# A change to a kernel

A Trainium2 kernel in Tile for eight cores. Each change is traced through the code before it is run; then its result is given, and at the end why.

## The inputs

From the reference program:

~~~python
kernel_name = 'mk_xattn_ffn_d1_seqx_r4_d457e2'
~~~

The reference program's inputs, by name, type and shape, before any split over the cores:

~~~text
x: bfloat16 [4, 512, 512]
ctx_1024: bfloat16 [4, 512, 256]
L0_xattn_Wq: bfloat16 [128, 256]
L0_xattn_bq: bfloat16 [128]
L0_xattn_Wk: bfloat16 [128, 256]
L0_xattn_bk: bfloat16 [128]
L0_ffn_gate_w: bfloat16 [8, 512]
L0_ffn_w_gate: bfloat16 [8, 512, 352]
L0_ffn_w_up: bfloat16 [8, 512, 352]
L0_ffn_w_down: bfloat16 [8, 352, 512]
L0_ffn_sw_gate: bfloat16 [512, 1408]
L0_ffn_sw_up: bfloat16 [512, 1408]
L0_ffn_sw_down: bfloat16 [1408, 512]
L0_ffn_shared_gate_w: bfloat16 [512, 1]
~~~

## The kernel

This version passes the check below.

~~~python
import concourse.bass as bass
import concourse.tile as tile
from concourse import mybir
from concourse.masks import make_identity, make_upper_triangular
from concourse.libnrt import PhysicalAddress
from concourse.replica_groups import get_dma_mask_from_physical, logical_to_physical_core_id
BF = mybir.dt.bfloat16
F32 = mybir.dt.float32
I32 = mybir.dt.int32
ACT = mybir.ActivationFunctionType
ALU = mybir.AluOpType
AX = mybir.AxisListType
ET = mybir.EngineType
CAP = 52
def input_shard_spec():
    ab = ("core_a", "core_b")
    return {
        "x": (ab, "hbm", None),
        "ctx_1024": (ab, None, None),
    }
def kernel(tc, ins, outs):
    nc = tc.nc
    E, I, H, IS, L = 8, 352, 512, 1408, 256
    C = CAP
    x, ctx = ins["x"], ins["ctx_1024"]
    out = outs[0]
    ICH = [(0, 128), (128, 128), (256, 96)]
    with (
        tc.sbuf_pool(name="const", bufs=1) as cp,
        tc.sbuf_pool(name="wts", bufs=1) as wp,
        tc.sbuf_pool(name="work", bufs=2) as kp,
        tc.psum_pool(name="ps", bufs=2) as ps,
        tc.psum_pool(name="psb", bufs=4) as psb,
        tc.psum_pool(name="pso", bufs=1) as pso,
    ):
        ctx_sb = cp.tile([128, 4, 256], BF, name="ctx_sb")
        wqk = cp.tile([128, 2, 256], BF, name="wqk")
        x_sb = cp.tile([128, 2, H], BF, name="x_sb")
        bqk = cp.tile([128, 2], BF, name="bqk")
        gw_sb = cp.tile([9, H], BF, name="gw_sb")
        swg = wp.tile([128, 4, IS], BF, name="swg")
        swu = wp.tile([128, 4, IS], BF, name="swu")
        swd = wp.tile([128, 11, H], BF, name="swd")
        wg = wp.tile([128, E, 4, I], BF, name="wg")
        wu = wp.tile([128, E, 4, I], BF, name="wu")
        wd = wp.tile([128, E, 3, H], BF, name="wd")
        ident = cp.tile([128, 128], BF, name="ident")
        tri = cp.tile([128, 128], BF, name="tri")
        iota = cp.tile([128, E, 64], BF, name="iota")
        ones = cp.tile([128, 1], BF, name="ones")
        bqk_f = cp.tile([128, 2], F32, name="bqk_f")
        nhalf = cp.tile([128, 2], F32, name="nhalf")
        phalf = cp.tile([128, 2], F32, name="phalf")
        scr = cp.tile([128, 1], F32, name="scr")
        wz = cp.tile([128, 128], BF, name="wz")
        ctxT = cp.tile([128, 2, 512], BF, name="ctxT")
        wT = cp.tile([128, 4, 128], BF, name="wT")
        kT = cp.tile([128, 512], BF, name="kT")
        qT = cp.tile([128, 512], BF, name="qT")
        xT = [cp.tile([128, 4, 128], BF, name=f"xT{t}") for t in range(2)]
        dgx = [[cp.tile([128, 128], BF, name=f"dgx{t}{i}") for i in range(2)] for t in range(2)]
        aT = [cp.tile([128, 4, 128], BF, name=f"aT{j}") for j in range(4)]
        x2 = [cp.tile([128, H], F32, name=f"x2_{t}") for t in range(2)]
        x2n = [cp.tile([128, H], BF, name=f"x2n{t}") for t in range(2)]
        x2T = cp.tile([128, 4, L], BF, name="x2T")
        gwT = cp.tile([128, 4, 9], BF, name="gwT")
        selh = [cp.tile([128, 9], BF, name=f"selh{t}") for t in range(2)]
        comb = [cp.tile([128, 9, 1], F32, name=f"comb{t}") for t in range(2)]
        cov = [cp.tile([128, E], BF, name=f"cov{t}") for t in range(2)]
        flag = cp.tile([1, 1 + E], I32, name="flag")
        P = [cp.tile([128, E, 64], BF, name=f"P{t}") for t in range(2)]
        Pw = [cp.tile([128, 4, 2, 64], BF, name=f"Pw{t}") for t in range(2)]
        PT = [cp.tile([128, 4, 128], BF, name=f"PT{t}") for t in range(2)]
        xg = [cp.tile([128, E * 2 * C], BF, name=f"xg{k}") for k in range(4)]
        hT = cp.tile([128, E, 3, 2, 64], BF, name="hT")
        Y = [[cp.tile([128, H], BF, name=f"Y{t}_{q}") for q in range(4)] for t in range(2)]
        hs = [cp.tile([128, L], BF, name=f"hs{c}") for c in range(11)]
        u = [cp.tile([128, H], F32, name=f"u{t}") for t in range(2)]
        pieces = [(0, 0, 256), (0, 256, H), (1, 0, 256), (1, 256, H)]
        y = [cp.tile([128, c1 - c0], BF, name=f"y{i}") for i, (t, c0, c1) in enumerate(pieces)]
        recv = [cp.tile([128, 7, c1 - c0], BF, name=f"recv{i}") for i, (t, c0, c1) in enumerate(pieces)]
        def tps(srcs, rows=128, pool=None, name="p_b"):
            if pool is None:
                pt = ps.tile([128, len(srcs), 128], BF, name="pt", tag="tp")
            else:
                pt = pool.tile([128, len(srcs), 128], BF, name=name)
            for i, s in enumerate(srcs):
                nc.tensor.transpose(pt[:, i, :rows], s, ident[:rows, :rows])
            return pt[:, :, :rows]
        def warm(n, pool):
            w = ps.tile([128, 128], F32, name="pt", tag="tp") if pool is ps else pool.tile([128, 128], F32, name="acc0")
            for _ in range(n):
                nc.tensor.matmul(w[:], wz[:], wz[:], start=True, stop=True)
        with tc.manual_schedule(engines={ET.PE, ET.DVE, ET.Activation, ET.Pool, ET.SP}):
            nc.sync.dma_start(out=ctx_sb[:], in_=ctx[0].rearrange("(j p) c -> p j c", p=128))
            nc.sync.dma_start(out=wqk[:, 0, :], in_=ins["L0_xattn_Wq"][:, :])
            nc.sync.dma_start(out=wqk[:, 1, :], in_=ins["L0_xattn_Wk"][:, :])
            nc.sync.dma_start(out=x_sb[:], in_=x[0].rearrange("(t p) h -> p t h", p=128))
            nc.sync.dma_start(out=bqk[:, 0:1], in_=ins["L0_xattn_bq"].rearrange("(p o) -> p o", o=1))
            nc.sync.dma_start(out=bqk[:, 1:2], in_=ins["L0_xattn_bk"].rearrange("(p o) -> p o", o=1))
            nc.sync.dma_start(out=gw_sb[0:8, :], in_=ins["L0_ffn_gate_w"][:, :])
            nc.sync.dma_start(out=gw_sb[8:9, :], in_=ins["L0_ffn_shared_gate_w"].rearrange("h o -> o h"))
            sg_v = ins["L0_ffn_sw_gate"].rearrange("(k p) i -> p k i", p=128)
            su_v = ins["L0_ffn_sw_up"].rearrange("(k p) i -> p k i", p=128)
            for c0, c1 in ((0, 640), (640, IS)):
                nc.sync.dma_start(out=swg[:, :, c0:c1], in_=sg_v[:, :, c0:c1])
                nc.sync.dma_start(out=swu[:, :, c0:c1], in_=su_v[:, :, c0:c1])
            for e in range(E):
                nc.sync.dma_start(out=wg[:, e], in_=ins["L0_ffn_w_gate"][e].rearrange("(k p) i -> p k i", p=128))
                nc.sync.dma_start(out=wu[:, e], in_=ins["L0_ffn_w_up"][e].rearrange("(k p) i -> p k i", p=128))
                nc.sync.dma_start(out=wd[:, e, 0:2, :], in_=ins["L0_ffn_w_down"][e, 0:256].rearrange("(k p) h -> p k h", p=128))
                nc.sync.dma_start(out=wd[0:96, e, 2, :], in_=ins["L0_ffn_w_down"][e, 256:352])
            nc.sync.dma_start(out=swd[:], in_=ins["L0_ffn_sw_down"].rearrange("(k p) h -> p k h", p=128))
            nc.vector.memset(wz[:], 0.0)
            make_identity(nc, ident[:])
            nc.gpsimd.memset(nhalf[:], -0.5)
            nc.vector.memset(phalf[:], 0.5)
            nc.vector.memset(scr[:], 0.0)
            nc.vector.memset(ones[:], 1.0)
            for t in range(2):
                nc.vector.memset(selh[t][:, 8:9], 0.5)
            nc.scalar.activation(scr[:], scr[:], ACT.Exp)
            make_upper_triangular(nc, tri[:], val=2.0, diag=False)
            nc.gpsimd.iota(iota[:], pattern=[[0, E], [1, 64]], base=-256, channel_multiplier=0,
                           allow_small_or_imprecise_dtypes=True)
            nc.gpsimd.memset(iota[:, :, C:64], 1024.0)
            nc.gpsimd.memset(hT[:], 0.0)
            warm(22, pso)
            def ctx_t(h):
                return tps([ctx_sb[:, j, c * 128:(c + 1) * 128] for c in range(2) for j in (2 * h, 2 * h + 1)])
            def ctx_out(h, copy, p):
                copy(ctxT[:, :, h * 256:h * 256 + 256].rearrange("p c (j q) -> p c j q", j=2), p.rearrange("p (c j) q -> p c j q", c=2))
            def w_t(w):
                p = tps([wqk[:, w, c * 128:(c + 1) * 128] for c in range(2)], pool=psb)
                nc.vector.tensor_copy(wT[:, 2 * w:2 * w + 2, :], p)
            ctx_out(0, nc.scalar.copy, ctx_t(0))
            w_t(1)
            ctx_out(1, nc.vector.tensor_copy, ctx_t(1))
            w_t(0)
            sm = kp.tile([128, 2], F32, name="sm")
            sqo = kp.tile([128, 512], BF, name="sqo")
            nc.scalar.activation(sqo[:], x_sb[:, 0, :], ACT.Identity, accum_out=sm[:, 0:1])
            nc.scalar.activation(sqo[:], x_sb[:, 0, :], ACT.Square, accum_out=sm[:, 1:2])
            nc.vector.tensor_copy(bqk_f[:], bqk[:])
            pk = psb.tile([128, 512], F32, name="p_b")
            pq0 = psb.tile([128, 512], F32, name="p_b")
            pq = psb.tile([128, 512], F32, name="p_b")
            for h in range(2):
                hsl = slice(h * 256, h * 256 + 256)
                for c in range(2):
                    nc.tensor.matmul(pk[:, hsl], wT[:, 2 + c, :], ctxT[:, c, hsl], start=(c == 0), stop=(c == 1))
            for p, lo, hi in ((pq0, 0, 128), (pq, 128, 512)):
                for c in range(2):
                    nc.tensor.matmul(p[:, lo:hi], wT[:, c, :], ctxT[:, c, lo:hi], start=(c == 0), stop=(c == 1))
            nc.scalar.activation(kT[:], pk[:], ACT.Identity, bias=bqk_f[:, 1:2])
            mv1 = [kp.tile([128, 2], F32, name=f"mva{t}") for t in range(2)]
            ve1 = kp.tile([128, 2], F32, name="ve1")
            sd1 = kp.tile([128, 2], F32, name="sd1")
            rs1 = kp.tile([128, 2], F32, name="rs1")
            sdh = kp.tile([128, 2], BF, name="sdh")
            sdl = kp.tile([128, 2], F32, name="sdl")
            nm1 = kp.tile([128, 2], F32, name="nm1")
            sta = kp.tile([128, 6], F32, name="sta")
            nc.vector.tensor_scalar_mul(nm1[:, 0:1], sm[:, 0:1], -1.0 / H)
            nc.vector.tensor_scalar_mul(mv1[0][:, 0:1], sm[:, 0:1], 1.0 / H)
            nc.vector.tensor_scalar(mv1[0][:, 1:2], sm[:, 1:2], 1.0 / H, 1e-5, ALU.mult, ALU.add)
            nc.vector.tensor_scalar_add(qT[:, 0:128], pq0[:, 0:128], bqk_f[:, 0:1])
            nc.vector.scalar_tensor_tensor(ve1[:, 0:1], mv1[0][:, 0:1], nm1[:, 0:1], mv1[0][:, 1:2], ALU.mult, ALU.add)
            nc.vector.bn_stats(sta[:], x_sb[:, 1, :])
            def std1(t):
                ts = slice(t, t + 1)
                nc.gpsimd.tensor_tensor(sd1[:, ts], ve1[:, ts], phalf[:, 0:1], ALU.pow)
                nc.gpsimd.tensor_copy(sdh[:, ts], sd1[:, ts])
                nc.gpsimd.tensor_sub(sdl[:, ts], sd1[:, ts], sdh[:, ts])
                nc.gpsimd.tensor_scalar_mul(dgx[t][0][:], ident[:], sd1[:, ts])
                nc.gpsimd.tensor_scalar_mul(dgx[t][1][:], ident[:], sdl[:, ts])
            std1(0)
            pxT = [tps([x_sb[:, t, k * 128:(k + 1) * 128] for k in range(4)], pool=(None, pso)[t], name="acc1") for t in range(2)]
            nc.scalar.activation(qT[:, 128:512], pq[:, 128:512], ACT.Identity, bias=bqk_f[:, 0:1])
            nc.scalar.copy(xT[0][:], pxT[0])
            sc = []
            for j in range(4):
                p = psb.tile([128, 512], F32, name="p_b")
                nc.tensor.matmul(p[:], qT[:, j * 128:(j + 1) * 128], kT[:], start=True, stop=True)
                sc.append(p)
            pg = tps([gw_sb[:, k * 128:(k + 1) * 128] for k in range(4)], rows=9)
            ex = [kp.tile([128, 512], BF, name=f"ex{j}") for j in range(4)]
            zs = [kp.tile([128, 1], F32, name=f"z{j}") for j in range(4)]
            dgs = [kp.tile([128, 128], BF, name=f"dg{j}") for j in range(4)]
            nms = [kp.tile([128, 1], F32, name=f"nm{j}") for j in range(4)]
            def rowmax(j):
                nc.vector.reduce_max(nms[j][:], sc[j][:], axis=AX.X, negate=True)
                nc.scalar.activation(ex[j][:], sc[j][:], ACT.Exp, bias=nms[j][:], accum_out=zs[j][:])
            rz = [kp.tile([128, 1], F32, name=f"rz{j}") for j in range(4)]
            def recip(j):
                nc.vector.reciprocal(rz[j][:], zs[j][:])
            def diag(j):
                nc.vector.tensor_scalar_mul(dgs[j][:], ident[:], rz[j][:])
            pa = [None] * 4
            def a_t(j):
                if j == 3:
                    pa[3] = [pa3a, pa3b]
                    ph = pa[3]
                else:
                    pa[j] = ps.tile([128, 4, 128], F32, name="pt", tag="tp") if j else pa0
                    ph = [pa[j][:, 0:2, :], pa[j][:, 2:4, :]]
                for k in range(4):
                    nc.tensor.matmul(ph[k // 2][:, k % 2, :], ex[j][:, k * 128:(k + 1) * 128], dgs[j][:], start=True, stop=True)
            pa0 = psb.tile([128, 4, 128], F32, name="p_b")
            pa3a = psb.tile([128, 2, 128], F32, name="p_b")
            at01 = psb.tile([128, 2, 128], F32, name="p_b")
            pa3b = psb.tile([128, 2, 128], F32, name="p_b")
            at = [[None, None], [None, None]]
            def fl(t, h):
                return at[t][h][:].rearrange("p j q -> p (j q)")
            def at_x(t, h, pool):
                at[t][h] = at01 if (t, h) == (0, 1) else pool.tile([128, 2, 128], F32, name=f"acc{t}" if pool is pso else "p_b")
                for i in range(2):
                    nc.tensor.matmul(fl(t, h), dgx[t][i][:], x_sb[:, t, h * 256:h * 256 + 256], start=(i == 0), stop=False)
            def attn(j, t):
                for k in range(4):
                    nc.tensor.matmul(at[t][j // 2][:, j % 2, :], xT[t][:, k, :], aT[j][:, k, :], start=False, stop=(j % 2 == 1 and k == 3))
            sts = [kp.tile([128, 2, 6], F32, name=f"stb{t}") for t in range(2)]
            mvb = kp.tile([128, 2, 2], F32, name="mvb")
            ve5 = kp.tile([128, 2], F32, name="ve5")
            veb = kp.tile([128, 2], F32, name="veb")
            rsb = kp.tile([128, 2], F32, name="rsb")
            nmr = kp.tile([128, 2], F32, name="nmr")
            def x2_stats(t, h):
                nc.vector.bn_stats(sts[t][:, h, :], fl(t, h))
            def x2_copy(t, h):
                nc.scalar.activation(x2[t][:, h * 256:h * 256 + 256], fl(t, h), ACT.Identity,
                                     bias=nm1[:, t:t + 1], scale=rs1[:, t:t + 1])
            def x2_rstd(t):
                nc.vector.bn_aggr(mvb[:, t, :], sts[t][:])
                nc.gpsimd.tensor_tensor(veb[:, t:t + 1], mvb[:, t, 1:2], ve5[:, t:t + 1], ALU.add)
                nc.gpsimd.tensor_tensor(rsb[:, t:t + 1], veb[:, t:t + 1], nhalf[:, 0:1], ALU.pow)
            rowmax(0)
            nc.vector.bn_aggr(mv1[1][:], sta[:])
            rowmax(1)
            nc.vector.tensor_scalar_add(ve1[:, 1:2], mv1[1][:, 1:2], 1e-5)
            rowmax(2)
            std1(1)
            nc.gpsimd.tensor_tensor(rs1[:], ve1[:], nhalf[:], ALU.pow)
            rowmax(3)
            recip(0)
            recip(1)
            at_x(0, 0, pso)
            at_x(0, 1, psb)
            nc.vector.tensor_copy(gwT[:], pg)
            diag(0)
            a_t(0)
            diag(1)
            a_t(1)
            recip(2)
            diag(2)
            a_t(2)
            recip(3)
            nc.scalar.copy(aT[0][:], pa[0][:])
            diag(3)
            a_t(3)
            attn(0, 0)
            nc.vector.tensor_copy(aT[1][:], pa[1][:])
            nc.scalar.copy(aT[2][:], pa[2][:])
            nc.vector.tensor_copy(aT[3][:, 2:4, :], pa[3][1][:])
            nc.scalar.copy(aT[3][:, 0:2, :], pa[3][0][:])
            nc.scalar.activation(scr[:], scr[:], ACT.Silu)
            nc.vector.tensor_copy(xT[1][:], pxT[1])
            for j in range(1, 4):
                attn(j, 0)
            at_x(1, 0, pso)
            at_x(1, 1, psb)
            for j in range(4):
                attn(j, 1)
            x2c = [kp.tile([128, H], BF, name=f"x2c{t}") for t in range(2)]
            dg2 = [kp.tile([128, 128], BF, name=f"dgr{t}") for t in range(2)]
            def x2_scale(t):
                nc.vector.tensor_scalar_mul(dg2[t][:], ident[:], rsb[:, t:t + 1])
            def x2_neg(t):
                nc.vector.tensor_scalar_mul(nmr[:, t:t + 1], mvb[:, t, 0:1], -1.0)
            def x2_cent(t, h):
                nc.scalar.activation(x2c[t][:, h * 256:h * 256 + 256], fl(t, h), ACT.Identity, bias=nmr[:, t:t + 1])
            x2_stats(0, 0)
            nc.vector.tensor_scalar_mul(ve5[:], ve1[:], 1e-5)
            x2_stats(0, 1)
            x2_rstd(0)
            x2_neg(0)
            for t in range(2):
                nc.vector.scalar_tensor_tensor(nm1[:, t:t + 1], mv1[t][:, 0:1], -1.0, rs1[:, t:t + 1], ALU.mult, ALU.mult)
            x2_cent(0, 0)
            x2_cent(0, 1)
            x2_copy(0, 1)
            x2_stats(1, 0)
            x2_scale(0)
            x2_stats(1, 1)
            x2_rstd(1)
            x2_neg(1)
            warm(4, ps)
            def gu_sh(c, p, t0, t1):
                for w, W in enumerate((swg, swu)):
                    for k in range(4):
                        nc.tensor.matmul(p[:, w, t0:t1], W[:, k, c * 128:(c + 1) * 128], x2T[:, k, t0:t1],
                                         start=(k == 0), stop=(k == 3))
            def act_sh(c, p):
                s = kp.tile([128, L], BF, name="s_g", bufs=4)
                nc.scalar.activation(s[:], p[:, 0, :], ACT.Silu)
                nc.vector.tensor_mul(hs[c][:], s[:], p[:, 1, :])
            thp, m8s = [], []
            def router_a(t):
                p = ps.tile([128, 9], F32, name="pt", tag="tp")
                for k in range(4):
                    nc.tensor.matmul(p[:], x2T[:, k, t * 128:(t + 1) * 128], gwT[:, k, :], start=(k == 0), stop=(k == 3))
                m8 = kp.tile([128, 8], F32, name=f"m8{t}")
                nc.vector.max(m8[:], p[:, 0:8])
                nc.vector.tensor_scalar(selh[t][:, 0:8], p[:, 0:8], m8[:, 1:2], 0.5, ALU.is_ge, ALU.mult)
                nb = kp.tile([128, 1], F32, name=f"nb{t}")
                nc.vector.tensor_scalar(nb[:], m8[:, 0:1], m8[:, 1:2], -0.5, ALU.add, ALU.mult)
                th = kp.tile([128, 9], F32, name=f"th{t}")
                nc.scalar.activation(th[:, 0:8], p[:, 0:8], ACT.Tanh, bias=nb[:])
                nc.scalar.activation(th[:, 8:9], p[:, 8:9], ACT.Tanh, scale=0.5)
                thp.append(th)
            def router_b(t):
                pos = ps.tile([128, E], F32, name="pt", tag="tp")
                nc.tensor.matmul(pos[:], tri[:], selh[t][:, 0:8], start=True, stop=True)
                pm = kp.tile([128, E, 1], BF, name=f"pm{t}")
                nc.vector.scalar_tensor_tensor(pm[:, :, 0], selh[t][:, 0:8], -512.0, pos[:], ALU.mult, ALU.add)
                nc.vector.tensor_tensor(P[t][:], iota[:], pm[:].broadcast_to([128, E, 64]), ALU.is_equal)
                nc.vector.scalar_tensor_tensor(comb[t][:, :, 0], thp[t][:], 1.0, selh[t][:], ALU.add, ALU.mult)
                nc.vector.scalar_tensor_tensor(cov[t][:], pos[:], C - 0.5, comb[t][:, 0:8, 0], ALU.is_ge, ALU.mult)
            pc = [psb.tile([128, 2, L], F32, name="p_b") for _ in range(3)]
            def x2_t(t):
                for h in range(2):
                    p = ps.tile([128, 2, 128], F32, name="pt", tag="tp")
                    for k in range(2):
                        nc.tensor.matmul(p[:, k, :], x2c[t][:, (2 * h + k) * 128:(2 * h + k + 1) * 128], dg2[t][:], start=True, stop=True)
                    (nc.scalar.copy if h else nc.vector.tensor_copy)(x2T[:, 2 * h:2 * h + 2, t * 128:(t + 1) * 128], p[:])
            x2_t(0)
            nc.vector.tensor_scalar(x2c[1][:, 0:256], fl(1, 0), mvb[:, 1, 0:1], None, ALU.subtract)
            x2_cent(1, 1)
            x2_copy(1, 1)
            x2_scale(1)
            router_a(0)
            gu_sh(0, pc[0], 0, 128)
            gu_sh(1, pc[1], 0, 128)
            x2_t(1)
            gu_sh(2, pc[2], 0, 128)
            router_a(1)
            for t in range(2):
                nc.gpsimd.tensor_scalar_mul(x2n[t][:], x2c[t][:], rsb[:, t:t + 1])
            gu_sh(0, pc[0], 128, L)
            act_sh(0, pc[0])
            gu_sh(1, pc[1], 128, L)
            act_sh(1, pc[1])
            router_b(0)
            gu_sh(2, pc[2], 128, L)
            act_sh(2, pc[2])
            def shared_gu(c):
                p = psb.tile([128, 2, L], F32, name="p_b")
                gu_sh(c, p, 0, L)
                act_sh(c, p)
            shared_gu(3)
            router_b(1)
            shared_gu(4)
            for t in range(2):
                pw4 = P[t][:].rearrange("p (q r) s -> p q r s", r=2)
                cb4 = comb[t][:, 0:8, :].rearrange("p (q r) o -> p q r o", r=2)
                for r in range(2):
                    nc.gpsimd.tensor_mul(Pw[t][:, :, r ^ t, :], pw4[:, :, r, :], cb4[:, :, r, :].broadcast_to([128, 4, 64]))
            def gather(t, k):
                p = psb.tile([128, E, C], F32, name="p_b")
                nc.tensor.matmul(p[:], x2n[t][:, k * 128:(k + 1) * 128], P[t][:, :, 0:C], start=True, stop=True)
                xv = xg[k][:].rearrange("p (q r) -> p q r", q=4)
                pv = p[:].rearrange("p (q r) s -> p q r s", r=2)
                if t == 0:
                    nc.scalar.copy(xv[:, :, 0:C], pv[:, :, 0, :])
                    nc.vector.tensor_copy(xv[:, :, 3 * C:4 * C], pv[:, :, 1, :])
                else:
                    (nc.scalar.copy if k % 2 else nc.vector.tensor_copy)(
                        xv[:, :, C:3 * C].rearrange("p q (r s) -> p q r s", r=2), pv)
            for i, c in enumerate(range(5, 11)):
                for j in ((0,), (1, 2), (3,), (4, 5), (6,), (7,))[i]:
                    gather(j // 4, j % 4)
                shared_gu(c)
            x2_copy(0, 0)
            x2_copy(1, 0)
            pf = ps.tile([1, 2, E], F32, name="pt", tag="tp")
            for t in range(2):
                nc.tensor.matmul(pf[:, t, :], ones[:], cov[t][:], start=True, stop=True)
            fm = kp.tile([1, 1 + E], F32, name="fm")
            nc.vector.reduce_max(fm[:, 0:1], pf[:].rearrange("p t e -> p (t e)"), axis=AX.X)
            nc.vector.reduce_max(fm[:, 1:1 + E], pf[:].rearrange("p t e -> p e t"), axis=AX.X)
            nc.vector.tensor_scalar(flag[:], fm[:], 0.0, None, ALU.is_gt)
            def down(e):
                p = ps.tile([128, H], F32, name="pt", tag="tp")
                for i, (o, m) in enumerate(ICH):
                    nc.tensor.matmul(p[:], hT[:m, e, i, :, :].rearrange("p a s -> p (a s)"), wd[:m, e, i, :],
                                     start=(i == 0), stop=(i == 2))
                a = e % 2
                nc.scalar.copy(Y[a][e // 2][0:64, :], p[0:64, :])
                nc.vector.tensor_copy(Y[1 - a][e // 2][64:128, :], p[64:128, :])
            for e in range(E):
                for i, (o, m) in enumerate(ICH):
                    p = psb.tile([128, 2, 2 * C], F32, name="p_b")
                    for w, W in enumerate((wg, wu)):
                        for k in range(4):
                            nc.tensor.matmul(p[:m, w, :], W[:, e, k, o:o + m], xg[k][:, e * 2 * C:(e + 1) * 2 * C],
                                             start=(k == 0), stop=(k == 3))
                    s = kp.tile([128, 2, C], BF, name="s_e", bufs=4)
                    nc.scalar.activation(s[:m], p[:m, 0, :].rearrange("p (a s) -> p a s", a=2), ACT.Silu)
                    nc.vector.tensor_mul(hT[:m, e, i, :, 0:C], s[:m], p[:m, 1, :].rearrange("p (a s) -> p a s", a=2))
                if e == 0:
                    for t in range(2):
                        p = tps([Pw[t][:, q].rearrange("p r s -> p (r s)") for q in range(4)])
                        nc.vector.tensor_copy(PT[t][:], p)
                else:
                    down(e - 1)
            def shared_down(i, lo, hi):
                t, c0, c1 = pieces[i]
                if lo == 0:
                    sh[i] = pso.tile([128, 256], F32, name=f"acc{i % 2}")
                for c in range(lo, hi):
                    nc.tensor.matmul(sh[i][:], hs[c][:, t * 128:(t + 1) * 128], swd[:, c, c0:c1], start=(c == 0), stop=(c == 10))
            sh = [None] * 4
            shared_down(0, 0, 3)
            down(E - 1)
            shared_down(0, 3, 11)
        fv = nc.values_load(flag[0:1, 0:1], min_val=0, max_val=1)
        with tc.If(fv != 0, preferred_fallthrough_block=False):
            with tc.For_i(0, E, 1) as e:
                fe = nc.values_load(flag[0:1, bass.ds(e + 1, 1)], min_val=0, max_val=1)
                with tc.If(fe != 0):
                    es = bass.ds(e, 1)
                    p = ps.tile([128, L], F32, name="pt", tag="tp")
                    for t in range(2):
                        nc.tensor.matmul(p[:, t * 128:(t + 1) * 128], cov[t][:, es].broadcast_to([128, 128]), ident[:],
                                         start=True, stop=True)
                    cb = kp.tile([128, L], BF, name="cb")
                    nc.scalar.copy(cb[:], p[:])
                    acc = [psb.tile([128, 512], F32, name="p_b") for t in range(2)]
                    for i, (o, m) in enumerate(ICH):
                        p = psb.tile([128, 2, L], F32, name="p_b")
                        for w, W in enumerate((wg, wu)):
                            for k in range(4):
                                nc.tensor.matmul(p[:m, w, :], W[:, es, k, o:o + m].rearrange("p a m -> p (a m)"), x2T[:, k, :],
                                                 start=(k == 0), stop=(k == 3))
                        s = kp.tile([128, L], BF, name="s_g", bufs=4)
                        nc.scalar.activation(s[:m], p[:m, 0, :], ACT.Silu)
                        h0 = kp.tile([128, L], BF, name="h0")
                        nc.vector.tensor_mul(h0[:m], s[:m], p[:m, 1, :])
                        h1 = kp.tile([128, L], BF, name="h1")
                        nc.vector.tensor_mul(h1[:m], h0[:m], cb[:m])
                        for t in range(2):
                            nc.tensor.matmul(acc[t][:], h1[:m, t * 128:(t + 1) * 128], wd[:m, es, i, :].rearrange("p a h -> p (a h)"),
                                             start=(i == 0), stop=(i == 2))
                    for t in range(2):
                        nc.vector.tensor_add(x2[t][:], acc[t][:], x2[t][:])
        ov = out.rearrange("b (s t p) h -> t p (b s) h", s=2, t=2)
        with tc.collective(replica_groups=[list(range(8))], shared_outs=[r[:] for r in recv], sems=9) as tcc:
            for i, (t, c0, c1) in enumerate(pieces):
                cs = slice(c0, c1)
                if i > 0:
                    shared_down(i, 0, 11)
                moe = psb.tile([128, c1 - c0], F32, name="p_b")
                for q in range(4):
                    nc.tensor.matmul(moe[:], PT[t][:, q, :], Y[t][q][:, cs], start=(q == 0), stop=(q == 3))
                nc.vector.scalar_tensor_tensor(u[t][:, cs], sh[i][:], comb[t][:, 8, :], x2[t][:, cs], ALU.mult, ALU.add)
                nc.vector.tensor_add(y[i][:], moe[:], u[t][:, cs])
                for arm in tc.SwitchCoreId([ET.Pool, ET.SP, ET.Activation], n=128):
                    rank = arm.logical % 8
                    root = logical_to_physical_core_id(arm.logical - rank, arm.node_id_4, trn_type="TRN2")
                    groups = ((1, 3, nc.sync), (3, 7, nc.sync), (7, 8, nc.scalar)) if i == 3 else ((1, 7, nc.sync), (7, 8, nc.scalar))
                    if rank == 0:
                        if i == 0:
                            tcc.wait_entry_barrier(synchronizes=[recv[0][:]])
                        nc.scalar.dma_start(out=ov[t][:, 0, cs], in_=y[i][:])
                        for g, (r0, r1, eng) in enumerate(groups):
                            total = 0
                            for r in range(r0, r1):
                                src = logical_to_physical_core_id(arm.logical + r, arm.node_id_4, trn_type="TRN2")
                                total += bin(get_dma_mask_from_physical(src, root)).count("1")
                            part = recv[i][:, r0 - 1:r1 - 1, :]
                            tcc.wait_inc(tcc.sems[2 * i + g], total, acquire=[part])
                            eng.dma_start(out=ov[t][:, r0:r1, cs], in_=part)
                    else:
                        pa = PhysicalAddress.from_phys(root)
                        tcc.remote_dma(recv[i][:, rank - 1, :], y[i][:], remote_sem=tcc.sems[2 * i + (rank >= 7) + (rank >= 3 and i == 3)], pid=pa.pnc, routing_id=pa.rid,
                                       dma_engine_mask=get_dma_mask_from_physical(arm.pa.phys, root))
~~~

## The check

Each version is built for the chip and then run in the instruction-level simulator with its race detector on. The run must end, and the outputs must be finite and agree with the reference within bounds. A version can fail by a data race, a semaphore race, a deadlock, NaN or inf, wrong values, a read of memory that it has not written, or a refusal by the build. The simulator fills memory that was never written with NaN and refuses most reads of bytes that still belong to an earlier tile. Tile gives a tile its slot at its first write; tiles of one tag take their slots in the order in which the code first writes them, while other ready work may be reordered; a deadlock over slots is found when the kernel is built.

## Change 1, to the kernel above

~~~diff
--- before.py
+++ after.py
@@ -11,7 +11,8 @@
 ALU = mybir.AluOpType
 AX = mybir.AxisListType
 ET = mybir.EngineType
-CAP = 52
+CAP = 56
+CAP2 = 92
 def input_shard_spec():
     ab = ("core_a", "core_b")
     return {
@@ -21,14 +22,14 @@
 def kernel(tc, ins, outs):
     nc = tc.nc
     E, I, H, IS, L = 8, 352, 512, 1408, 256
-    C = CAP
+    W, C2 = CAP, CAP2
     x, ctx = ins["x"], ins["ctx_1024"]
     out = outs[0]
     ICH = [(0, 128), (128, 128), (256, 96)]
     with (
         tc.sbuf_pool(name="const", bufs=1) as cp,
         tc.sbuf_pool(name="wts", bufs=1) as wp,
-        tc.sbuf_pool(name="work", bufs=2) as kp,
+        tc.sbuf_pool(name="work", bufs=1) as kp,
         tc.psum_pool(name="ps", bufs=2) as ps,
         tc.psum_pool(name="psb", bufs=4) as psb,
         tc.psum_pool(name="pso", bufs=1) as pso,
@@ -46,7 +47,8 @@
         wd = wp.tile([128, E, 3, H], BF, name="wd")
         ident = cp.tile([128, 128], BF, name="ident")
         tri = cp.tile([128, 128], BF, name="tri")
-        iota = cp.tile([128, E, 64], BF, name="iota")
+        iota = [cp.tile([128, E, 64], BF, name=f"iota{t}") for t in range(2)]
+        two = cp.tile([128, 128], BF, name="two")
         ones = cp.tile([128, 1], BF, name="ones")
         bqk_f = cp.tile([128, 2], F32, name="bqk_f")
         nhalf = cp.tile([128, 2], F32, name="nhalf")
@@ -71,7 +73,7 @@
         P = [cp.tile([128, E, 64], BF, name=f"P{t}") for t in range(2)]
         Pw = [cp.tile([128, 4, 2, 64], BF, name=f"Pw{t}") for t in range(2)]
         PT = [cp.tile([128, 4, 128], BF, name=f"PT{t}") for t in range(2)]
-        xg = [cp.tile([128, E * 2 * C], BF, name=f"xg{k}") for k in range(4)]
+        xg = [cp.tile([128, E * C2], BF, name=f"xg{k}") for k in range(4)]
         hT = cp.tile([128, E, 3, 2, 64], BF, name="hT")
         Y = [[cp.tile([128, H], BF, name=f"Y{t}_{q}") for q in range(4)] for t in range(2)]
         hs = [cp.tile([128, L], BF, name=f"hs{c}") for c in range(11)]
@@ -117,13 +119,15 @@
             nc.vector.memset(phalf[:], 0.5)
             nc.vector.memset(scr[:], 0.0)
             nc.vector.memset(ones[:], 1.0)
+            nc.vector.memset(two[:], 2.0)
             for t in range(2):
                 nc.vector.memset(selh[t][:, 8:9], 0.5)
             nc.scalar.activation(scr[:], scr[:], ACT.Exp)
             make_upper_triangular(nc, tri[:], val=2.0, diag=False)
-            nc.gpsimd.iota(iota[:], pattern=[[0, E], [1, 64]], base=-256, channel_multiplier=0,
-                           allow_small_or_imprecise_dtypes=True)
-            nc.gpsimd.memset(iota[:, :, C:64], 1024.0)
+            for t in range(2):
+                nc.gpsimd.iota(iota[t][:], pattern=[[0, E], [1 - 2 * t, 64]], base=-256 + t * (W - 1), channel_multiplier=0,
+                               allow_small_or_imprecise_dtypes=True)
+                nc.gpsimd.memset(iota[t][:, :, W:64], 1024.0)
             nc.gpsimd.memset(hT[:], 0.0)
             warm(22, pso)
             def ctx_t(h):
@@ -297,9 +301,9 @@
             x2_neg(1)
             warm(4, ps)
             def gu_sh(c, p, t0, t1):
-                for w, W in enumerate((swg, swu)):
+                for w, M in enumerate((swg, swu)):
                     for k in range(4):
-                        nc.tensor.matmul(p[:, w, t0:t1], W[:, k, c * 128:(c + 1) * 128], x2T[:, k, t0:t1],
+                        nc.tensor.matmul(p[:, w, t0:t1], M[:, k, c * 128:(c + 1) * 128], x2T[:, k, t0:t1],
                                          start=(k == 0), stop=(k == 3))
             def act_sh(c, p):
                 s = kp.tile([128, L], BF, name="s_g", bufs=4)
@@ -320,13 +324,26 @@
                 nc.scalar.activation(th[:, 8:9], p[:, 8:9], ACT.Tanh, scale=0.5)
                 thp.append(th)
             def router_b(t):
-                pos = ps.tile([128, E], F32, name="pt", tag="tp")
-                nc.tensor.matmul(pos[:], tri[:], selh[t][:, 0:8], start=True, stop=True)
+                pos = ps.tile([128, 2, E], F32, name="pt", tag="tp")
+                nc.tensor.matmul(pos[:, 0, :], tri[:], selh[t][:, 0:8], start=True, stop=True)
+                sel = selh[t][:, 0:8]
+                if t == 1:
+                    nc.tensor.matmul(pos[:, 1, :], tri[:], selh[1][:, 0:8], start=True, stop=False)
+                    nc.tensor.matmul(pos[:, 1, :], two[:], selh[0][:, 0:8], start=False, stop=True)
+                    selk = kp.tile([128, E], BF, name="selk")
+                    nc.vector.scalar_tensor_tensor(selk[:], pos[:, 1, :], C2 - 0.5, sel, ALU.is_lt, ALU.mult)
+                    sel = selk[:]
                 pm = kp.tile([128, E, 1], BF, name=f"pm{t}")
-                nc.vector.scalar_tensor_tensor(pm[:, :, 0], selh[t][:, 0:8], -512.0, pos[:], ALU.mult, ALU.add)
-                nc.vector.tensor_tensor(P[t][:], iota[:], pm[:].broadcast_to([128, E, 64]), ALU.is_equal)
+                nc.vector.scalar_tensor_tensor(pm[:, :, 0], sel, -512.0, pos[:, 0, :], ALU.mult, ALU.add)
+                nc.vector.tensor_tensor(P[t][:], iota[t][:], pm[:].broadcast_to([128, E, 64]), ALU.is_equal)
                 nc.vector.scalar_tensor_tensor(comb[t][:, :, 0], thp[t][:], 1.0, selh[t][:], ALU.add, ALU.mult)
-                nc.vector.scalar_tensor_tensor(cov[t][:], pos[:], C - 0.5, comb[t][:, 0:8, 0], ALU.is_ge, ALU.mult)
+                if t == 1:
+                    late = kp.tile([128, E], F32, name="late")
+                    nc.vector.tensor_scalar(late[:], pos[:, 1, :], C2 - 0.5, None, ALU.is_ge)
+                    nc.vector.scalar_tensor_tensor(late[:], pos[:, 0, :], W - 0.5, late[:], ALU.is_ge, ALU.max)
+                    nc.gpsimd.tensor_mul(cov[1][:], late[:], comb[1][:, 0:8, 0])
+                else:
+                    nc.vector.scalar_tensor_tensor(cov[0][:], pos[:, 0, :], W - 0.5, comb[0][:, 0:8, 0], ALU.is_ge, ALU.mult)
             pc = [psb.tile([128, 2, L], F32, name="p_b") for _ in range(3)]
             def x2_t(t):
                 for h in range(2):
@@ -366,17 +383,15 @@
                 cb4 = comb[t][:, 0:8, :].rearrange("p (q r) o -> p q r o", r=2)
                 for r in range(2):
                     nc.gpsimd.tensor_mul(Pw[t][:, :, r ^ t, :], pw4[:, :, r, :], cb4[:, :, r, :].broadcast_to([128, 4, 64]))
-            def gather(t, k):
-                p = psb.tile([128, E, C], F32, name="p_b")
-                nc.tensor.matmul(p[:], x2n[t][:, k * 128:(k + 1) * 128], P[t][:, :, 0:C], start=True, stop=True)
-                xv = xg[k][:].rearrange("p (q r) -> p q r", q=4)
-                pv = p[:].rearrange("p (q r) s -> p q r s", r=2)
-                if t == 0:
-                    nc.scalar.copy(xv[:, :, 0:C], pv[:, :, 0, :])
-                    nc.vector.tensor_copy(xv[:, :, 3 * C:4 * C], pv[:, :, 1, :])
-                else:
-                    (nc.scalar.copy if k % 2 else nc.vector.tensor_copy)(
-                        xv[:, :, C:3 * C].rearrange("p q (r s) -> p q r s", r=2), pv)
+            def gather(f, k):
+                p = psb.tile([128, 4, C2], F32, name="p_b")
+                fs = slice(4 * f, 4 * f + 4)
+                for t, lo, hi in ((0, 0, W), (1, C2 - W, W), (1, W, C2)):
+                    w0 = t * (C2 - W)
+                    nc.tensor.matmul(p[:, :, lo:hi], x2n[t][:, k * 128:(k + 1) * 128], P[t][:, fs, lo - w0:hi - w0],
+                                     start=(lo != C2 - W), stop=(t == 1))
+                (nc.scalar.copy if k % 2 else nc.vector.tensor_copy)(
+                    xg[k][:, f * 4 * C2:(f + 1) * 4 * C2], p[:].rearrange("p e s -> p (e s)"))
             for i, c in enumerate(range(5, 11)):
                 for j in ((0,), (1, 2), (3,), (4, 5), (6,), (7,))[i]:
                     gather(j // 4, j % 4)
@@ -400,14 +415,16 @@
                 nc.vector.tensor_copy(Y[1 - a][e // 2][64:128, :], p[64:128, :])
             for e in range(E):
                 for i, (o, m) in enumerate(ICH):
-                    p = psb.tile([128, 2, 2 * C], F32, name="p_b")
-                    for w, W in enumerate((wg, wu)):
+                    p = psb.tile([128, 2, C2], F32, name="p_b")
+                    for w, M in enumerate((wg, wu)):
                         for k in range(4):
-                            nc.tensor.matmul(p[:m, w, :], W[:, e, k, o:o + m], xg[k][:, e * 2 * C:(e + 1) * 2 * C],
+                            nc.tensor.matmul(p[:m, w, :], M[:, e, k, o:o + m], xg[k][:, e * C2:(e + 1) * C2],
                                              start=(k == 0), stop=(k == 3))
-                    s = kp.tile([128, 2, C], BF, name="s_e", bufs=4)
-                    nc.scalar.activation(s[:m], p[:m, 0, :].rearrange("p (a s) -> p a s", a=2), ACT.Silu)
-                    nc.vector.tensor_mul(hT[:m, e, i, :, 0:C], s[:m], p[:m, 1, :].rearrange("p (a s) -> p a s", a=2))
+                    s = kp.tile([128, C2], BF, name="s_e", bufs=4)
+                    nc.scalar.activation(s[:m], p[:m, 0, :], ACT.Silu)
+                    for t in range(2):
+                        w0 = t * (C2 - W)
+                        nc.vector.tensor_mul(hT[:m, e, i, t, 0:W], s[:m, w0:w0 + W], p[:m, 1, w0:w0 + W])
                 if e == 0:
                     for t in range(2):
                         p = tps([Pw[t][:, q].rearrange("p r s -> p (r s)") for q in range(4)])
@@ -434,20 +451,20 @@
                     for t in range(2):
                         nc.tensor.matmul(p[:, t * 128:(t + 1) * 128], cov[t][:, es].broadcast_to([128, 128]), ident[:],
                                          start=True, stop=True)
-                    cb = kp.tile([128, L], BF, name="cb")
+                    cb = kp.tile([128, L], BF, name="cb", bufs=2)
                     nc.scalar.copy(cb[:], p[:])
                     acc = [psb.tile([128, 512], F32, name="p_b") for t in range(2)]
                     for i, (o, m) in enumerate(ICH):
                         p = psb.tile([128, 2, L], F32, name="p_b")
-                        for w, W in enumerate((wg, wu)):
+                        for w, M in enumerate((wg, wu)):
                             for k in range(4):
-                                nc.tensor.matmul(p[:m, w, :], W[:, es, k, o:o + m].rearrange("p a m -> p (a m)"), x2T[:, k, :],
+                                nc.tensor.matmul(p[:m, w, :], M[:, es, k, o:o + m].rearrange("p a m -> p (a m)"), x2T[:, k, :],
                                                  start=(k == 0), stop=(k == 3))
                         s = kp.tile([128, L], BF, name="s_g", bufs=4)
                         nc.scalar.activation(s[:m], p[:m, 0, :], ACT.Silu)
-                        h0 = kp.tile([128, L], BF, name="h0")
+                        h0 = kp.tile([128, L], BF, name="h0", bufs=2)
                         nc.vector.tensor_mul(h0[:m], s[:m], p[:m, 1, :])
-                        h1 = kp.tile([128, L], BF, name="h1")
+                        h1 = kp.tile([128, L], BF, name="h1", bufs=2)
                         nc.vector.tensor_mul(h1[:m], h0[:m], cb[:m])
                         for t in range(2):
                             nc.tensor.matmul(acc[t][:], h1[:m, t * 128:(t + 1) * 128], wd[:m, es, i, :].rearrange("p a h -> p (a h)"),
~~~

### Trace

1. Hunks in the diff's order.
 - `CAP` becomes 56, `CAP2 = 92` is new; `W, C2` replace `C`.
 - Pool `work` goes from bufs=2 to bufs=1.
 - `iota` becomes two tiles; `two` [128,128] is new.
 - `xg` becomes [128, 736] per k (it was 832).
 - `two` is memset; `iota[1]` counts down; columns from `W` up get 1024.
 - `gu_sh`, the expert loop and the overflow loop rename loop variable `W` to `M`.
 - `router_b`: `pos` is [128,2,E], with `selk` and `late` for t=1, and `cov[1]` is written on Pool.
 - `gather(f, k)`: one PSUM tile [128,4,92], three matmuls, one copy.
 - Expert loop: `p` [128,2,92], `s` [128,92], two multiplies into `hT`.
 - `cb`, `h0`, `h1` get bufs=2.

2. Names. Does any `C` or clobbered `W` survive? Former uses of `C` (xg, the iota memset, cov, gather, the expert loop's `p`, s_e, hT) are all rewritten. All three `for w, W in enumerate` loops now bind `M`, so `W` stays 56 wherever it is read. This closes.

3. Pool `work` at bufs=1. Would a tag be allocated twice and wait on itself? `sm`, `sqo`, `ve1`, `fm`, `selk` and `late` are created once; `m8{t}`, `nb{t}`, `th{t}`, `pm{t}`, `ex{j}` and `x2c{t}` carry their index. Repeated tags are `s_g` (bufs=4), `s_e` (bufs=4), and `cb`, `h0`, `h1` (bufs=2), all explicit. No new slot wait arises. Space shrinks: xg loses 192 B per k, and the pool's single-use tags halve, against 1024 B for the second iota and 256 B for `two`.

4. `iota[1]`. The base is -256+55 = -201 with step -1, so slot s holds -201-s: s=0 gives -201, s=55 gives -256. Slots 56..63 are overwritten by 1024. A token with position q has pm = 0.5·(-512)+q = -256+q, which matches s = 55-q. All integers from -256 to -129 are exact in bf16. An unselected token has pm = q ≥ 0 and matches nothing. This closes.

5. `router_b(1)`. `pos[:,0]` is the rank inside half 1. `pos[:,1]` is that rank plus 2.0·0.5 summed over every half-0 row, that is q+n0. `start=True` on `pos[:,1]` clears the bank's bits but, as the Trainium skill's PSUM page states, not the data, so `pos[:,0]` stays. `two` then accumulates with start=False onto set bits. Each Vector instruction has at most one PSUM input (`pos`), within the same page's limit of one. The Pool multiply touches only `late`, `comb[1]` and `cov[1]`, all SBUF. `late` is written whole by `tensor_scalar` before its in-place max. `cov[1]` covers q+n0 ≥ 92 or q ≥ 56, and kept tokens are exactly the rest. `cov[0]` covers q ≥ 56. This is consistent.

6. `gather` columns. Half 0's token q sits at column q, up to 55. Half 1's slot s sits at column 36+s = 91-q. A kept half-1 token has q+n0 ≤ 91, so its column is at least n0 and does not meet half 0's. The overlap 36..55 adds one value to zero.

7. `gather` bits. The tile is 4·92·4 = 1472 B, within one 2 KiB bank.
 - Matmul one: lo=0, start=True, columns 0..55 of each expert, bits set there.
 - Matmul two: lo=36, start=False, P[1] slots 0..19, adds onto set bits.
 - Matmul three: lo=56, start=True, P[1] slots 20..55; it clears bits, overwrites 56..91 and leaves 0..55's data.
 Does the missing stop over columns 0..35 matter? The PSUM page says the last flag has no observable effect on hardware. The copy fills `xg[k][:, f*368:(f+1)*368]`; f=0 and f=1, with k=0..3, fill all 736 columns. `P[1]` is written in `router_b(1)`, which precedes the loop at `range(5, 11)`. This closes.

8. Expert loop. `p[:m, w, :]` takes 92 columns from `xg[k][:, e*92:(e+1)*92]`; expert e sits there, since f·368 + (e mod 4)·92 = 92e. Then `hT[:m, e, i, t, 0:W]` takes s[0:56] for t=0 and s[36:92] for t=1. The destination has 64 slots, with 56..63 zero from the memset. So index a of `hT[..., a, ...]` is now half a for every expert.

9. Does the consumer of `hT` agree with that? In the old code, `xv[:, :, 0:C]` was half 0 of the even expert, `xv[:, :, 3*C:4*C]` was half 0 of the odd expert, and `C:3*C` held half 1 of both. So expert 2q had order (half 0, half 1), and expert 2q+1 had (half 1, half 0). `down` relies on it: `a = e % 2`, `Y[a][e // 2][0:64, :]` from p[0:64], and `Y[1 - a][e // 2][64:128, :]` from p[64:128]. These lines are untouched by the diff.

10. By hand with the new order.
 - e=0: a=0. Y[0][0][0:64] receives half 0 and Y[1][0][64:128] half 1. `Pw[t][:, :, r ^ t, :]` puts r=0 at index 0 for t=0 and index 1 for t=1. This agrees.
 - e=1: a=1. Y[1][0][0:64] = p[0:64], now half 0's slots. Y[0][0][64:128] = p[64:128], now half 1's slots. `Pw[1]` for r=1 goes to index 0, so PT[1] rows 0..63 hold half 1's slot weights and multiply half 0's expert outputs. `Pw[0]` for r=1 goes to index 1, so PT[0] rows 64..127 hold half 0's weights and multiply half 1's window.
 - e=7: a=1, with the same swap into Y[..][3].
 Is there a compensating swap anywhere? `hT` is indexed by plain `t`, `xg` has one ascending layout per expert, and the `Pw` line is context only. None exists. For experts 1, 3, 5 and 7 each token gets another token's output, or the wrong slot of the shared window.

11. Size and finiteness. All Y rows are written from finite p, so no NaN follows. Each token picks two of eight experts, so most tokens carry an odd one, whose whole routed term is wrong in `moe`, hence in `y` and `out`. The overflow loop uses its own path and does not mend this.

12. The rest. The overflow loop changes only names and explicit bufs. The collective, its semaphores and switch arms are untouched. PSUM tags keep one bank per tile, and `gather` still holds one `psb` tile at a time. No deadlock or race suspicion is left.

13. Forecast: the build and run should end without a race, and the odd experts' halves come out exchanged between Y[0] and Y[1] on every schedule. That gives finite but wrong outputs. The only uncertainty is the bound of the check against the size of the routed term.

Verdict before the run: it gives wrong values (chance of passing: 4 in 100).

### Result

The version deadlocked.

~~~text
concourse.bass_interp.DeadlockException: Deadlock detected!
Tile nm1_388 (needed by I-409, InstTensorReduce from kernel.py::196) is waiting for a slot of tag 'nm1' (without tag= or offset=, a tile's tag is its name) of pool 'work' (bufs=1); all of that tag's slots are held by nm1_337.
If the tiles on a line above must be live at the same time, raise bufs= for their tag or give some of them another tag.
Core 0, ins I-410, InstActivation from kernel.py::197 deadlocked waiting for instruction I-409, InstTensorReduce from kernel.py::196 to complete in instruction I-410
Core 0, ins I-411, InstTensorScalarPtr from kernel.py::245 deadlocked waiting for instruction I-409, InstTensorReduce from kernel.py::196 to start in instruction I-411
Core 0, ins I-412, InstTensorReduce from kernel.py::196 deadlocked waiting for instruction I-411, InstTensorScalarPtr from kernel.py::245 to start in instruction I-412
Core 0, ins I-413, InstActivation from kernel.py::197 deadlocked waiting for instruction I-412, InstTensorReduce from kernel.py::196 to complete in instruction I-413
Core 0, ins I-413, InstActivation from kernel.py::197 deadlocked waiting for instruction I-410, InstActivation from kernel.py::197 to start in instruction I-413
Core 0, ins I-414, InstTensorTensor from kernel.py::176 deadlocked waiting for instruction I-411, InstTensorScalarPtr from kernel.py::245 to complete in instruction I-414
Core 0, ins I-415, InstTensorCopy from kernel.py::177 deadlocked waiting for instruction I-414, InstTensorTensor from kernel.py::176 to complete in instruction I-415
Core 0, ins I-416, InstTensorTensor from kernel.py::178 deadlocked waiting for instruction I-414, InstTensorTensor from kernel.py::176 to complete in instruction I-416
Core 0, ins I-416, InstTensorTensor from kernel.py::178 deadlocked waiting for instruction I-415, InstTensorCopy from kernel.py::177 to complete in instruction I-416
Core 0, ins I-417, InstTensorScalarPtr from kernels/kernel
~~~

## Trying a fix

Tile nm1_388 is `nms[1]`: its name `f"nm{j}"` gives the tag `nm1`, which the [128, 2] tile `nm1` (nm1_337) also has. Line 196, I-409, is the `reduce_max` of `rowmax(1)`. The slot is freed only after the last `x2_copy`, behind I-409 in program order. I-410 is its Exp, I-411 the `ve1` add, and I-414 to I-416 belong to `std1(1)`; the last line is cut. Two slots hid the clash until `bufs=1`; step 3 missed it. Both tiles must live together, so they need two slots or two tags; renaming `nms` keeps the smaller pool. No other `work` names collide. Steps 9 and 10 found a second fault behind it: `down` and `Pw` expect odd experts' halves exchanged in `hT`. Index `t ^ (e % 2)` at the write restores that.

~~~diff
--- before.py
+++ after.py
@@ -192,5 +192,5 @@
             zs = [kp.tile([128, 1], F32, name=f"z{j}") for j in range(4)]
             dgs = [kp.tile([128, 128], BF, name=f"dg{j}") for j in range(4)]
-            nms = [kp.tile([128, 1], F32, name=f"nm{j}") for j in range(4)]
+            nms = [kp.tile([128, 1], F32, name=f"nmx{j}") for j in range(4)]
             def rowmax(j):
                 nc.vector.reduce_max(nms[j][:], sc[j][:], axis=AX.X, negate=True)
@@ -425,5 +425,5 @@
                     for t in range(2):
                         w0 = t * (C2 - W)
-                        nc.vector.tensor_mul(hT[:m, e, i, t, 0:W], s[:m, w0:w0 + W], p[:m, 1, w0:w0 + W])
+                        nc.vector.tensor_mul(hT[:m, e, i, t ^ (e % 2), 0:W], s[:m, w0:w0 + W], p[:m, 1, w0:w0 + W])
                 if e == 0:
                     for t in range(2):
~~~

Tag `nm1` now has one tile, so `rowmax(1)` waits for no slot. The rename adds one small tag to a pool that shrank. For odd experts half 1 lands at index 0 and reaches `Y[1]` rows 0 to 63, half 0 at index 1 and reaches `Y[0]` rows 64 to 127, as `Pw` expects. Slots 56 to 63 stay zero. The remaining risk is a further fault in the shared window of `gather` or in `cov`, whose arithmetic recounts cleanly. Chance of passing: 88 in 100.

The patched version passed the check.

The run confirms that the renamed tag and the new `hT` index pass together; the patched version was not run on a chip. The patch cures the deadlock and keeps `bufs=1`, the shared window and every other part of the change. It gives up no overlap: it adds one small tag and no ordering. No run tested either hunk alone, so the need for `t ^ (e % 2)` rests on the code.

## Why change 1 failed

By the message, a tile without `tag=` or `offset=` has its name as tag, and a tag has as many slots as its pool's `bufs`, unless its tiles give their own `bufs=`, as `s_g` does. Two tiles of one tag that must live together therefore need two slots or two tags. Before the change, the second slot of pool `work` protected these lines.

The second fault has a rule of its own: the half order at which `hT` is written must be the one that `down` and `Pw` read. The old `xg` layout supplied it for odd experts; the one ascending window does not, so in the patched version the write index does.

On a chip. The build stops while the instructions are being ordered, so no program exists and nothing reaches a chip.

The trace in hindsight. Step 3 went wrong. It asked the right question, whether a tag is allocated twice at bufs=1, then listed indexed names as safe because they "carry their index" and closed with "No new slot wait arises". It never compared the names an f-string expands to with the plain names, and it lists neither `nm1` nor the `nm{j}` family. Writing out nm0, nm1, nm2, nm3, then seeing that the plain `nm1` is still read in `x2_copy` through `bias=nm1[:, t:t + 1]`, shows the wait before any run. Step 12's "No deadlock or race suspicion is left" falls with it, and so do step 13's forecast that the build and run should end and the verdict of wrong values: the build stopped before any value was computed.

Steps 9 and 10 found a second fault: odd experts' halves swapped between `hT` and `down`. It lies in the failing version's code, but the deadlock came earlier, so no run shows its effect. The patched version does not have it.

To carry over. When a Tile pool's `bufs` is lowered, expand every f-string tile name and compare the results with all other names and tags in that pool: where more tiles of one tag must be live at once than it has slots, a later one waits for a slot, and the kernel deadlocks if the release of that slot lies behind the wait.
